# A change to a kernel

A Trainium2 kernel in Tile for eight cores. Each change is traced through the code before it is run; then its result is given, and at the end why.

## The inputs

From the reference program:

~~~python
kernel_name = 'mk_sandwich_d1_jaxref_r8_4f4f7a'
_drawn_inputs = setup_float32
def setup_float32(seed: int=0):
    np.random.seed(seed)
    _w = jnp.asarray
    def _L0_attn_setup():
        import jax, jax.numpy as jnp
        import numpy as np
        B, S, D = (4, 128, 128)
        H, M = (16, 64)
        HD = D // H
        key = jax.random.key(0)
        ks = jax.random.split(key, 8)
        return {'query': jax.random.normal(ks[0], (B, S, D), dtype=jnp.float32), 'w_qkv': jax.random.normal(ks[1], (3 * D, D), dtype=jnp.float32) * D ** (-0.5), 'b_qkv': jax.random.normal(ks[2], (3 * D,), dtype=jnp.float32) * 0.02, 'w_out': jax.random.normal(ks[3], (D, D), dtype=jnp.float32) * D ** (-0.5), 'b_out': jax.random.normal(ks[4], (D,), dtype=jnp.float32) * 0.02, 'freq_q': jax.random.normal(ks[5], (H, M, HD), dtype=jnp.float32), 'freq_k': jax.random.normal(ks[6], (H, M, HD), dtype=jnp.float32), 'freq_v': jax.random.normal(ks[7], (H, M, HD), dtype=jnp.float32)}
    _L0_attn_in = _L0_attn_setup()
    def _L0_ffn_setup():
        import jax, jax.numpy as jnp
        import numpy as np
        B, S, H, F, E, K = (2, 128, 128, 256, 8, 2)
        key = jax.random.key(0)
        ks = jax.random.split(key, 5)
        scale_h = 1.0 / np.sqrt(H)
        scale_f = 1.0 / np.sqrt(F)
        return {'inputs': jax.random.normal(ks[0], (B, S, H), dtype=jnp.float32), 'router_w': jax.random.normal(ks[1], (H, E), dtype=jnp.float32) * scale_h, 'w1': jax.random.normal(ks[2], (E, H, F), dtype=jnp.float32) * scale_h, 'w3': jax.random.normal(ks[3], (E, H, F), dtype=jnp.float32) * scale_h, 'w2': jax.random.normal(ks[4], (E, F, H), dtype=jnp.float32) * scale_f}
    _L0_ffn_in = _L0_ffn_setup()
    _d = {'L0_attn_query': _L0_attn_in['query'], 'L0_attn_w_qkv': _L0_attn_in['w_qkv'], 'L0_attn_b_qkv': _L0_attn_in['b_qkv'], 'L0_attn_w_out': _L0_attn_in['w_out'], 'L0_attn_b_out': _L0_attn_in['b_out'], 'L0_attn_freq_q': _L0_attn_in['freq_q'], 'L0_attn_freq_k': _L0_attn_in['freq_k'], 'L0_attn_freq_v': _L0_attn_in['freq_v'], 'L0_ffn_router_w': _L0_ffn_in['router_w'], 'L0_ffn_w1': _L0_ffn_in['w1'], 'L0_ffn_w3': _L0_ffn_in['w3'], 'L0_ffn_w2': _L0_ffn_in['w2']}
    _x0 = _d['L0_attn_query']
    _d['L0_attn_query'] = jax.random.normal(jax.random.fold_in(jax.random.key(0), 1), (8, 512, 128), dtype=_x0.dtype)
    del _x0
    return _d
def setup_float32(seed=0):
    import zlib
    import numpy as np
    out = dict(_drawn_inputs(seed))
    spreads = {}
    factors = {'L0_attn_b_out': 3.857}
    for name, (base, spread) in spreads.items():
        noise = np.random.default_rng([zlib.crc32(name.encode()), seed]).standard_normal(out[name].shape)
        drawn = base * np.exp(spread * noise) if base else spread * noise
        out[name] = jnp.asarray(drawn.astype(out[name].dtype))
    for name, factor in factors.items():
        out[name] = (out[name] * factor).astype(out[name].dtype)
    return out
def setup_inputs():
    return {k: jnp.asarray(v).astype(jnp.bfloat16) for k, v in setup_float32(0).items()}
~~~

## The kernel

This version passes the check below.

~~~python
from contextlib import ExitStack
import numpy as np
import ml_dtypes
from concourse import mybir
from concourse.libnrt import (
    PhysicalAddress,
    get_dma_mask_from_physical,
    logical_to_physical_core_id,
)
F32 = mybir.dt.float32
BF16 = mybir.dt.bfloat16
ALU = mybir.AluOpType
ACTF = mybir.ActivationFunctionType
AX = mybir.AxisListType
POOL = mybir.EngineType.Pool
SP = mybir.EngineType.SP
S, D, H, M, HD, E, FF = 512, 128, 16, 64, 8, 8, 256
EPS = 1e-5
def input_shard_spec():
    return {"L0_attn_query": (("core_a", "core_b", "hbm"), None, None)}
def _constants():
    t = np.arange(S)
    f = np.arange(M)
    ang = 2.0 * np.pi * ((t[:, None] * f[None, :]) % S) / S
    dft = np.concatenate([np.cos(ang), np.sin(ang)], axis=1)
    dft_p = dft.reshape(128, 4, 128)
    inv = np.ascontiguousarray(dft_p.transpose(2, 1, 0)).reshape(128, 512)
    blk = (np.arange(128)[:, None] // HD == np.arange(128)[None, :] // HD).astype(np.float32)
    c16 = np.concatenate([np.eye(128), np.eye(128) - 1.0 / 128], axis=1).astype(ml_dtypes.bfloat16)
    return (dft_p.reshape(128, 512).astype(np.float32), blk, inv.astype(np.float32),
            inv.astype(ml_dtypes.bfloat16), c16)
def kernel(tc, ins, outs):
    nc = tc.nc
    V, A, P, PE, SY = nc.vector, nc.scalar, nc.gpsimd, nc.tensor, nc.sync
    x_d = ins["L0_attn_query"]
    out_d = outs[0]
    np_dft, np_blk, np_d32, np_d16, np_c16 = _constants()
    dft_d = nc.inline_tensor(np_dft, name="k_dft")
    blk_d = nc.inline_tensor(np_blk, name="k_blk")
    d32_d = nc.inline_tensor(np_d32, name="k_d32")
    d16_d = nc.inline_tensor(np_d16, name="k_d16")
    c16_d = nc.inline_tensor(np_c16, name="k_c16")
    with (
        tc.sbuf_pool(name="sb", bufs=1) as sb,
        tc.sbuf_pool(name="work", bufs=4) as wk,
        tc.psum_pool(name="ps", bufs=1) as ps,
    ):
        _n = [0]
        def T(shape, dt=F32, name=None):
            _n[0] += 1
            return sb.tile(list(shape), dt, name=name or f"t{_n[0]}")
        def PS(tag):
            _n[0] += 1
            return ps.tile([128, 512], F32, name=f"p{_n[0]}", tag=tag, bufs=2)
        recv = T([128, 8, 4, 128], BF16, "recv")
        with tc.manual_schedule(), ExitStack() as stack:
            _body(tc, nc, ins, x_d, out_d, dft_d, blk_d, d32_d, d16_d, c16_d, T, PS, wk, recv, stack)
def _body(tc, nc, ins, x_d, out_d, dft_d, blk_d, d32_d, d16_d, c16_d, T, PS, wk, recv, stack):
    V, A, P, PE, SY = nc.vector, nc.scalar, nc.gpsimd, nc.tensor, nc.sync
    x = T([128, 4, 128], BF16, "x")
    SY.dma_start(out=x[:], in_=x_d[0].rearrange("(p c) d -> p c d", c=4))
    wq = T([128, 3, 128], BF16, "wq")
    SY.dma_start(out=wq[:], in_=ins["L0_attn_w_qkv"][:, :].rearrange("(j o) d -> o j d", j=3))
    c16 = T([128, 256], BF16, "c16")
    SY.dma_start(out=c16[:], in_=c16_d[:, :])
    dft = T([128, 4, 128], F32, "dft")
    SY.dma_start(out=dft[:], in_=dft_d[:, :].rearrange("p (c f) -> p c f", c=4))
    fr = T([128, 128], BF16, "fr")
    P.dma_start(out=fr[0:64].rearrange("m (h d) -> m h d", h=H), in_=ins["L0_attn_freq_q"][:, :, :].rearrange("h m d -> m h d"))
    P.dma_start(out=fr[64:128].rearrange("m (h d) -> m h d", h=H), in_=ins["L0_attn_freq_k"][:, :, :].rearrange("h m d -> m h d"))
    frv = T([128, 128], BF16, "frv")
    P.memset(frv[64:128], 0.0)
    P.dma_start(out=frv[0:64].rearrange("m (h d) -> m h d", h=H), in_=ins["L0_attn_freq_v"][:, :, :].rearrange("h m d -> m h d"))
    wo = T([128, 128], BF16, "wo")
    SY.dma_start(out=wo[:], in_=ins["L0_attn_w_out"][:, :])
    rw = T([128, 8], BF16, "rw")
    SY.dma_start(out=rw[:], in_=ins["L0_ffn_router_w"][:, :])
    bo = T([128, 128], BF16, "bo")
    V.memset(bo[:], 0.0)
    SY.dma_start(out=bo[:, 0:1], in_=ins["L0_attn_b_out"][:].rearrange("(p a) -> p a", a=1))
    bq = T([128, 384], BF16, "bq")
    V.memset(bq[:], 0.0)
    SY.dma_start(out=bq[0:1, :], in_=ins["L0_attn_b_qkv"][:].rearrange("(a p) -> a p", a=1))
    blk = T([128, 128], F32, "blk")
    SY.dma_start(out=blk[:], in_=blk_d[:, :])
    w1 = T([128, E, FF], BF16, "w1")
    w3 = T([128, E, FF], BF16, "w3")
    w2 = T([128, E, 2, 128], BF16, "w2")
    SY.dma_start(out=w2[:], in_=ins["L0_ffn_w2"][:, :, :].rearrange("e (p g) h -> p e g h", g=2))
    d16 = T([128, 4, 128], BF16, "d16")
    SY.dma_start(out=d16[:], in_=d16_d[:, :].rearrange("p (c f) -> p c f", c=4))
    d32 = T([128, 4, 128], F32, "d32")
    SY.dma_start(out=d32[:], in_=d32_d[:, :].rearrange("p (c f) -> p c f", c=4))
    SY.dma_start(out=w1[:], in_=ins["L0_ffn_w1"][:, :, :].rearrange("e h f -> h e f"))
    SY.dma_start(out=w3[:], in_=ins["L0_ffn_w3"][:, :, :].rearrange("e h f -> h e f"))
    ident, center = c16[:, 0:128], c16[:, 128:256]
    A.preload_act_table_set("natural_log_exp_and_others")
    wz = T([128, 512], BF16, "wz")
    V.memset(wz[:], 0.0)
    epst = T([128, 1], F32, "epst")
    V.memset(epst[:], EPS)
    mhalf = T([128, 4], F32, "mhalf")
    V.memset(mhalf[:], -0.5)
    prod = T([128, 2, 65], F32, "prod")
    V.memset(prod[:], 0.0)
    e512 = T([128, 128], BF16, "e512")
    V.memset(e512[:], 0.0)
    V.memset(e512[0:1, 0:1], 512.0)
    def warm(n, cols=512, tag="c"):
        t = PS(tag)
        for _ in range(n):
            PE.matmul(t[:, 0:cols], wz[:, 0:128], wz[:, 0:cols], start=True, stop=True)
    warm(5)
    s1 = T([128, 4])
    V.reduce_sum(s1[:], x[:], axis=AX.X)
    q1 = T([128, 4])
    junk = T([128, 4, 128], BF16, "junk")
    for c in range(3):
        A.activation(junk[:, c], x[:, c], ACTF.Square, accum_out=q1[:, c:c + 1])
    V.scalar_tensor_tensor(junk[:, 3], x[:, 3], 1.0, x[:, 3], ALU.mult, ALU.mult, accum_out=q1[:, 3:4])
    nm2 = T([128, 4])
    V.scalar_tensor_tensor(nm2[:], s1[:], -1.0 / 16384, s1[:], ALU.mult, ALU.mult)
    var1 = T([128, 4], F32, "var1")
    V.scalar_tensor_tensor(var1[:], q1[:], 1.0 / 128, nm2[:], ALU.mult, ALU.add)
    lnv = T([128, 4])
    A.activation(lnv[:], var1[:], ACTF.Ln, bias=epst[:])
    r1 = T([128, 4], F32, "r1")
    A.activation(r1[:], lnv[:], ACTF.Exp, scale=-0.5)
    wt_ps = PS("g")
    for j in range(3):
        PE.matmul(wt_ps[:, j * 128:(j + 1) * 128], wq[:, j], ident, start=True, stop=True)
    mean = T([128, 4], F32, "mean")
    V.tensor_scalar(mean[:], s1[:], 1.0 / 128, None, ALU.mult)
    wtb = T([128, 384], BF16, "wtb")
    V.tensor_copy(wtb[:], wt_ps[:, 0:384])
    xc = T([128, 4, 128], F32, "xc")
    P.tensor_tensor(xc[:], x[:], mean[:].unsqueeze(2).to_broadcast([128, 4, 128]), ALU.subtract)
    hident = T([128, 128], BF16, "hident")
    P.tensor_scalar(hident[:], ident, 0.5, None, ALU.mult)
    xt_ps = PS("y")
    for c in range(4):
        PE.matmul(xt_ps[:, c * 128:(c + 1) * 128], x[:, c], ident, start=True, stop=True)
    warm(1)
    wj_ps = PS("g")
    PE.matmul(wj_ps[:, 0:384], center, wtb[:], start=True, stop=True)
    xh = T([128, 4, 128], F32, "xh")
    for c in (0, 1):
        V.tensor_scalar(xh[:, c], x[:, c], r1[:, c:c + 1], None, ALU.mult)
    for c in (2, 3):
        A.activation(xh[:, c], x[:, c], ACTF.Identity, scale=r1[:, c:c + 1])
    xf_ps = PS("u")
    for i, c in enumerate((0, 2, 1, 3)):
        PE.matmul(xf_ps[:, 0:128], xh[:, c], dft[:, c], start=(i == 0), stop=(i == 3))
    wt = T([128, 384], F32, "wt")
    A.copy(wt[:, 0:256], wj_ps[:, 0:256])
    A.copy(wt[:, 256:384], wj_ps[:, 256:384])
    xt = T([128, 512], BF16, "xt")
    A.copy(xt[:], xt_ps[:])
    xf = T([128, 128], F32, "xf")
    V.tensor_copy(xf[:], xf_ps[:, 0:128])
    f_ps = PS("g")
    PE.matmul(f_ps[:, 0:128], fr[:], ident, start=True, stop=True)
    PE.matmul(f_ps[:, 128:192], frv[:], ident[:, 0:64], start=True, stop=True)
    rwc_ps = PS("y")
    PE.matmul(rwc_ps[:, 0:8], center, rw[:], start=True, stop=True)
    wo_ps = PS("c")
    PE.matmul(wo_ps[:, 0:128], wo[:], center, start=True, stop=True)
    PE.matmul(wo_ps[:, 144:272], bo[:], center, start=True, stop=True)
    woc = T([128, 128], BF16, "woc")
    boc = T([128, 128], F32, "boc")
    A.copy(woc[:], wo_ps[:, 0:128])
    A.copy(boc[:], wo_ps[:, 144:272])
    ft = T([128, 192], F32, "ft")
    V.tensor_copy(ft[:], f_ps[:, 0:192])
    gqk = T([128, 64], F32, "gqk")
    V.tensor_tensor(gqk[:], ft[:, 0:64], ft[:, 64:128], ALU.mult)
    w2s = T([128, 16], F32, "w2s")
    w2mf = T([128, 16], F32, "w2mf")
    w2c = T([128, E, 2, 128], BF16, "w2c")
    w2f = w2[:].rearrange("p e g h -> p (e g) h")
    w2cf = w2c[:].rearrange("p e g h -> p (e g) h")
    junk3 = T([128, 128], BF16, "junk3")
    def w2sum_act(a, b):
        for k in range(a, b):
            A.activation(junk3[:], w2f[:, k], ACTF.Identity, scale=1.0 / 128, accum_out=w2mf[:, k:k + 1])
    def w2sum_dve(a, b):
        V.reduce_sum(w2s[:, a:b], w2f[:, a:b], axis=AX.X)
        V.tensor_scalar(w2mf[:, a:b], w2s[:, a:b], 1.0 / 128, None, ALU.mult)
    def w2sub(a, b):
        P.tensor_tensor(w2cf[:, a:b], w2f[:, a:b], w2mf[:, a:b].unsqueeze(2).to_broadcast([128, b - a, 128]), ALU.subtract)
    def bias(j, tag):
        t = PS(tag)
        PE.matmul(t[:, 0:128], bq[:, j * 128:(j + 1) * 128], e512[:], start=True, stop=False)
        return t
    def project(j, t):
        PE.matmul(t[:, 0:128], wt[:, j * 128:(j + 1) * 128], xf[:], start=False, stop=True)
        return t[:, 0:128].rearrange("p (r f) -> p r f", r=2)
    kb, qb, vb = bias(1, "u"), bias(0, "g"), bias(2, "c")
    k_ps = project(1, kb)
    q_ps = project(0, qb)
    v_ps = project(2, vb)
    kg = T([128, 2, 64], F32, "kg")
    V.tensor_tensor(kg[:], k_ps, gqk[:].unsqueeze(1).to_broadcast([128, 2, 64]), ALU.mult)
    rwc_hi = T([128, 8], BF16, "rwc_hi")
    V.tensor_copy(rwc_hi[:], rwc_ps[:, 0:8])
    V.tensor_tensor(prod[:, :, 0:64], q_ps, kg[:], ALU.mult)
    rwc_lo = T([128, 8], BF16, "rwc_lo")
    V.tensor_tensor(rwc_lo[:], rwc_ps[:, 0:8], rwc_hi[:], ALU.subtract)
    sc_ps = PS("u")
    PE.matmul(sc_ps[:, 0:65], blk[:], prod[:, 0], start=True, stop=False)
    PE.matmul(sc_ps[:, 0:65], blk[:], prod[:, 1], start=False, stop=True)
    PE.matmul(wo_ps[:, 128:136], wo[:], rwc_hi[:], start=True, stop=False)
    PE.matmul(wo_ps[:, 128:136], wo[:], rwc_lo[:], start=False, stop=True)
    PE.matmul(wo_ps[:, 272:280], bo[:], rwc_hi[:], start=True, stop=False)
    PE.matmul(wo_ps[:, 272:280], bo[:], rwc_lo[:], start=False, stop=True)
    w2sum_act(0, 4)
    w2sum_dve(9, 12)
    nmx = T([128, 1], F32, "nmx")
    V.reduce_max(nmx[:], sc_ps[:, 0:65], axis=AX.X, negate=True)
    ex = T([128, 65], F32, "ex")
    den0 = T([128, 1], F32, "den0")
    A.activation(ex[:], sc_ps[:, 0:65], ACTF.Exp, bias=nmx[:], accum_out=den0[:])
    xz_ps = PS("y")
    for c in range(4):
        PE.matmul(xz_ps[:, c * 8:c * 8 + 8], xt[:, c * 128:(c + 1) * 128], rwc_hi[:], start=True, stop=False)
        PE.matmul(xz_ps[:, c * 8:c * 8 + 8], xt[:, c * 128:(c + 1) * 128], rwc_lo[:], start=False, stop=True)
    warm(20, 128, "y")
    we = T([128, 8], F32, "we")
    V.tensor_copy(we[:], wo_ps[:, 128:136])
    bext = T([128, 8], F32, "bext")
    V.tensor_copy(bext[:], wo_ps[:, 272:280])
    vf = T([128, 2, 64], F32, "vf")
    V.tensor_tensor(vf[:], v_ps, ft[:, 128:192].unsqueeze(1).to_broadcast([128, 2, 64]), ALU.mult)
    den = T([128, 1], F32, "den")
    V.scalar_tensor_tensor(den[:], ex[:, 64:65], float(S - M - 1), den0[:], ALU.mult, ALU.add)
    xz = T([128, 4, 8], F32, "xz")
    V.tensor_copy(xz[:].rearrange("p c e -> p (c e)"), xz_ps[:, 0:32])
    rden = T([128, 1], F32, "rden")
    V.reciprocal(rden[:], den[:])
    o16 = T([128, 2, 64], BF16, "o16")
    o32 = T([128, 2, 64], F32, "o32")
    exb = ex[:, 0:64].unsqueeze(1).to_broadcast([128, 2, 64])
    V.scalar_tensor_tensor(o16[:], exb, rden[:], vf[:], ALU.mult, ALU.mult)
    V.scalar_tensor_tensor(o32[:], exb, rden[:], vf[:], ALU.mult, ALU.mult)
    w2sum_act(4, 9)
    w2sub(0, 4)
    w2sub(4, 8)
    w2sub(8, 12)
    ow_ps = PS("u")
    PE.matmul(ow_ps[:, 0:128], o16[:].rearrange("p r f -> p (r f)"), woc[:], start=True, stop=True)
    oe_ps = PS("u")
    PE.matmul(oe_ps[:, 0:8], o32[:].rearrange("p r f -> p (r f)"), we[:], start=True, stop=True)
    ow = T([128, 128], BF16, "ow")
    V.tensor_tensor(ow[:], ow_ps[:, 0:128], boc[:], ALU.add)
    a_ps = [PS("y"), PS("y")]
    for c in range(4):
        PE.matmul(a_ps[c % 2][:, (c // 2) * 128:(c // 2) * 128 + 128], d16[:, c], ow[:], start=True, stop=True)
    oe = T([128, 8], F32, "oe")
    V.tensor_tensor(oe[:], oe_ps[:, 0:8], bext[:], ALU.add)
    az_ps = [PS("u"), PS("u")]
    for c in range(4):
        PE.matmul(az_ps[c // 2][:, (c % 2) * 8:(c % 2) * 8 + 8], d32[:, c], oe[:], start=True, stop=True)
    def a_c(c):
        return a_ps[c % 2][:, (c // 2) * 128:(c // 2) * 128 + 128]
    cc = stack.enter_context(tc.collective(replica_groups=[list(range(8))], shared_outs=[recv[:]], sems=2))
    vp1 = T([128, 4], F32, "vp1")
    V.tensor_scalar(vp1[:], var1[:], 1.0 + EPS, None, ALU.add)
    qa = T([128, 4], F32, "qa")
    sxa = T([128, 4], F32, "sxa")
    ra = T([128, 4], F32, "ra")
    r2 = T([128, 4], F32, "r2")
    ln_ = T([128, 4])
    junk2 = T([128, 4, 128], BF16, "junk2")
    hA, hB = slice(0, 2), slice(2, 4)
    t1, t2, v2 = T([128, 4]), T([128, 4]), T([128, 4])
    z, z2, mx, dd, dr, sel, th = (T([128, 4, 8]) for _ in range(7))
    sm = T([128, 4])
    comb = T([128, 4, 8], BF16, "comb")
    x1c = T([128, 4, 128], BF16, "x1c")
    dg = T([128, 4, 128], BF16, "dg")
    xT = T([128, 512], BF16, "xT")
    def sq(c):
        A.activation(junk[:, c], a_c(c), ACTF.Square, accum_out=qa[:, c:c + 1])
    def sx(c):
        V.scalar_tensor_tensor(junk2[:, c], a_c(c), 1.0 / 64, x[:, c], ALU.mult, ALU.mult, accum_out=sxa[:, c:c + 1])
    def var2(h, k):
        if k == 0:
            V.scalar_tensor_tensor(t1[:, h], ra[:, h], -EPS, sxa[:, h], ALU.mult, ALU.add)
        elif k == 1:
            V.tensor_tensor(t2[:, h], t1[:, h], ra[:, h], ALU.mult)
        else:
            V.tensor_tensor(v2[:, h], t2[:, h], vp1[:, h], ALU.add)
    def residual(c):
        V.scalar_tensor_tensor(x1c[:, c], a_c(c), ra[:, c:c + 1], xc[:, c], ALU.mult, ALU.add)
    def diag(c):
        V.tensor_scalar(dg[:, c], ident, r2[:, c:c + 1], None, ALU.mult)
    def transpose(cs, tag):
        t = PS(tag)
        for i, c in enumerate(cs):
            PE.matmul(t[:, i * 128:(i + 1) * 128], x1c[:, c], dg[:, c], start=True, stop=True)
        return t
    def zed(h, k):
        if k == 0:
            V.tensor_tensor(z[:, h], az_ps[h.start // 2][:, 0:16].rearrange("p (c e) -> p c e", c=2),
                            ra[:, h].unsqueeze(2).to_broadcast([128, 2, 8]), ALU.mult)
        else:
            V.tensor_tensor(z2[:, h], z[:, h], xz[:, h], ALU.add)
    def top2(h):
        for c in range(h.start, h.stop):
            V.max(mx[:, c], z2[:, c])
        V.tensor_tensor(sm[:, h], mx[:, h, 0], mx[:, h, 1], ALU.add)
        V.tensor_tensor(sel[:, h], z2[:, h], mx[:, h, 1:2].to_broadcast([128, 2, 8]), ALU.is_ge)
        V.scalar_tensor_tensor(dd[:, h], z2[:, h], 2.0, sm[:, h].unsqueeze(2).to_broadcast([128, 2, 8]), ALU.mult, ALU.subtract)
    def scaled(h):
        V.tensor_tensor(dr[:, h], dd[:, h], r2[:, h].unsqueeze(2).to_broadcast([128, 2, 8]), ALU.mult)
    def tanh(h):
        A.activation(th[:, h], dr[:, h], ACTF.Tanh, scale=0.5)
    def combine(h):
        V.scalar_tensor_tensor(comb[:, h], th[:, h], 1.0, sel[:, h], ALU.add, ALU.mult)
    sq(0)
    sx(1)
    sq(1)
    sx(0)
    A.activation(ln_[:, hA], qa[:, hA], ACTF.Ln, bias=epst[:], scale=1.0 / 128)
    A.activation(ra[:, hA], ln_[:, hA], ACTF.Exp, scale=-0.5)
    sq(2)
    sq(3)
    w2sum_dve(12, 16)
    w2sub(12, 16)
    var2(hA, 0)
    zed(hA, 0)
    var2(hA, 1)
    zed(hA, 1)
    var2(hA, 2)
    A.activation(ln_[:, hA], v2[:, hA], ACTF.Ln)
    A.activation(r2[:, hA], ln_[:, hA], ACTF.Exp, scale=-0.5)
    A.preload_act_table(ACTF.Silu)
    qe = T([128, 4])
    residual(0)
    residual(1)
    warm(12, 256)
    diag(0)
    diag(1)
    xtA = transpose((0, 1), "g")
    top2(hA)
    V.tensor_copy(xT[:, 0:256], xtA[:, 0:256])
    scaled(hA)
    tanh(hA)
    V.tensor_scalar(qe[:, hB], qa[:, hB], 1.0 / 128, EPS, ALU.mult, ALU.add)
    P.tensor_tensor(ra[:, hB], qe[:, hB], mhalf[:, 0:2], ALU.pow)
    sx(3)
    combine(hA)
    sx(2)
    var2(hB, 0)
    zed(hB, 0)
    var2(hB, 1)
    zed(hB, 1)
    var2(hB, 2)
    P.tensor_tensor(r2[:, hB], v2[:, hB], mhalf[:, 0:2], ALU.pow)
    top2(hB)
    xs = T([128, E, 512], BF16, "xs")
    sgs, hhs, cbps = {}, {}, {}
    y_ps = {}
    def G(i):
        hf, e = divmod(i, E)
        g_ps = PS("g")
        for f2 in range(2):
            PE.matmul(g_ps[:, f2 * 256:f2 * 256 + 256], w1[:, e, f2::2], xT[:, hf * 256:hf * 256 + 256], start=True, stop=True)
        sgs[i] = wk.tile([128, 512], BF16, name=f"sg{i}", tag="sg", bufs=12)
        A.activation(sgs[i][:], g_ps[:], ACTF.Silu)
    def CB(p):
        hf, q = divmod(p, 4)
        t = PS("c")
        for k in range(2):
            for c in range(2):
                PE.matmul(t[:, k * 256 + c * 128:k * 256 + c * 128 + 128],
                          comb[:, 2 * hf + c, 2 * q + k:2 * q + k + 1].to_broadcast([128, 128]), hident[:], start=True, stop=True)
        cbps[p] = t
    def XS(p, direct=False):
        hf, q = divmod(p, 4)
        src = cbps.pop(p)[:]
        if direct:
            for k in range(2):
                V.tensor_tensor(xs[:, 2 * q + k, hf * 256:hf * 256 + 256], src[:, k * 256:k * 256 + 256],
                                xT[:, hf * 256:hf * 256 + 256], ALU.mult)
            return
        if not direct:
            cbs = wk.tile([128, 512], BF16, name=f"cbs{p}", tag="cbs", bufs=3)
            A.copy(cbs[:], src)
            src = cbs[:]
        o = xs[:, 2 * q:2 * q + 2, hf * 256:hf * 256 + 256]
        (V if direct else P).tensor_tensor(o, src.rearrange("p (e t) -> p e t", e=2),
                                           xT[:, hf * 256:hf * 256 + 256].unsqueeze(1).to_broadcast([128, 2, 256]), ALU.mult)
    def U(i):
        hf, e = divmod(i, E)
        u_ps = PS("u")
        for f2 in range(2):
            PE.matmul(u_ps[:, f2 * 256:f2 * 256 + 256], w3[:, e, f2::2], xs[:, e, hf * 256:hf * 256 + 256], start=True, stop=True)
        hhs[i] = wk.tile([128, 512], BF16, name=f"hh{i}", tag="hh", bufs=4)
        V.tensor_tensor(hhs[i][:], u_ps[:], sgs.pop(i)[:], ALU.mult)
    def W(i):
        hf, e = divmod(i, E)
        if e == 0:
            y = PS("y")
            PE.matmul(y[:, 0:256], wz[:, 0:128], wz[:, 0:256], start=True, stop=False)
            y_ps[hf] = [y[:, 0:128], y[:, 128:256]]
        hh = hhs.pop(i)
        for c in range(2):
            for f2 in range(2):
                PE.matmul(y_ps[hf][c], hh[:, f2 * 256 + c * 128:f2 * 256 + c * 128 + 128],
                          w2c[:, e, f2], start=False, stop=(e == E - 1 and f2 == 1 and c == 1))
    x1 = T([128, 4, 128], F32, "x1")
    def addmean(c):
        P.tensor_scalar(x1[:, c], x1c[:, c], mean[:, c:c + 1], None, ALU.add)
    qy = [T([128, 2], F32, f"qy{h}") for h in range(2)]
    ry = [T([128, 2], F32, f"ry{h}") for h in range(2)]
    def squares(hf):
        for c in range(2):
            A.activation(junk[:, c], y_ps[hf][c], ACTF.Square, accum_out=qy[hf][:, c:c + 1])
    def rstd_pow(hf):
        vy = T([128, 2], F32, f"vy{hf}")
        V.tensor_scalar(vy[:], qy[hf][:], 1.0 / 128, EPS, ALU.mult, ALU.add)
        P.tensor_tensor(ry[hf][:], vy[:], mhalf[:, 0:2], ALU.pow)
    def rstd_act(hf):
        ly = T([128, 2], F32, f"ly{hf}")
        A.activation(ly[:], qy[hf][:], ACTF.Ln, bias=epst[:], scale=1.0 / 128)
        A.activation(ry[hf][:], ly[:], ACTF.Exp, scale=-0.5)
    def output(hf, c):
        V.scalar_tensor_tensor(recv[:, 0, 2 * hf + c], y_ps[hf][c], ry[hf][:, c:c + 1],
                               x1[:, 2 * hf + c], ALU.mult, ALU.add)
    def gather(hf):
        half = slice(2 * hf, 2 * hf + 2)
        for arm in tc.SwitchCoreId([POOL, SP]):
            r = arm.logical % 8
            base = arm.logical - r
            phys = lambda lg: logical_to_physical_core_id(lg, arm.node_id_4, trn_type="TRN2")
            if r:
                dst = PhysicalAddress.from_phys(phys(base))
                cc.remote_dma(recv[:, r, half], recv[:, 0, half], remote_sem=cc.sems[hf],
                              pid=dst.pnc, routing_id=dst.rid,
                              dma_engine_mask=get_dma_mask_from_physical(phys(arm.logical), phys(base)))
            else:
                cc.wait_entry_barrier(synchronizes=[recv[:, 1:8, half]])
                total = sum(bin(get_dma_mask_from_physical(phys(base + k), phys(base))).count("1") for k in range(1, 8))
                cc.wait_inc(cc.sems[hf], total, acquire=[recv[:, 1:8, half]])
                SY.dma_start(out=out_d[:, :, :].rearrange("b (p c) d -> p b c d", c=4)[:, :, half], in_=recv[:, :, half])
    G(0)
    G(1)
    CB(0)
    CB(1)
    XS(0, direct=True)
    XS(1)
    residual(2)
    residual(3)
    diag(2)
    diag(3)
    scaled(hB)
    G(2)
    tanh(hB)
    for i in range(16):
        if i + 3 < 16:
            G(i + 3)
        if i % 2 == 0 and i // 2 + 2 < 8:
            CB(i // 2 + 2)
            XS(i // 2 + 2)
        U(i)
        if i == 0:
            addmean(0)
            addmean(1)
        if i == 1:
            combine(hB)
        if i == 2:
            xtB = transpose((2, 3), "g")
            A.copy(xT[:, 256:512], xtB[:, 0:256])
            addmean(2)
            addmean(3)
        if i > 1:
            W(i - 2)
        if i == 9:
            squares(0)
            rstd_pow(0)
        if i == 11:
            output(0, 0)
            output(0, 1)
        if i == 13:
            gather(0)
            A.preload_act_table_set("natural_log_exp_and_others")
    W(14)
    W(15)
    squares(1)
    rstd_act(1)
    output(1, 0)
    output(1, 1)
    gather(1)
~~~

## The check

Each version is built for the chip and then run in the instruction-level simulator with its race detector on. The run must end, and the outputs must be finite and agree with the reference within bounds. A version can fail by a data race, a semaphore race, a deadlock, NaN or inf, wrong values, a read of memory that it has not written, or a refusal by the build. The simulator fills memory that was never written with NaN and refuses most reads of bytes that still belong to an earlier tile. Tile gives a tile its slot at its first write; tiles of one tag take their slots in the order in which the code first writes them, while other ready work may be reordered; a deadlock over slots is found when the kernel is built. The race detector takes semaphore waits and drains, with what follows from them, as order. Queue order serves between TensorE's matmuls and transposes, except in the row-tile case below; on another engine it does not order a compute instruction's write after an earlier compute instruction's read, whatever the distance. It also counts as data races, when nothing orders them, two engines on one PSUM bank and 32-partition quadrant, reads included; two matmuls from different row tiles of one tiling mode into one bank and quadrant; and two Pool instructions in which different Q7 cores both read or both write the same 16 partitions, the cores being counted from each operand's start partition. A wait on an engine's compute instruction covers its earlier compute instructions. Most reads of SBUF or PSUM bytes last written under another tensor's name are refused, padding included.

## Change 1, to the kernel above

~~~diff
--- before.py
+++ after.py
@@ -376,8 +376,23 @@
                 PE.matmul(t[:, k * 256 + c * 128:k * 256 + c * 128 + 128],
                           comb[:, 2 * hf + c, 2 * q + k:2 * q + k + 1].to_broadcast([128, 128]), hident[:], start=True, stop=True)
         cbps[p] = t
+    cbd = T([128, E, 512], BF16, "cbd")
+    def spread(hf, e0):
+        cols = slice(hf * 256, hf * 256 + 256)
+        t = PS("c")
+        for c in range(2):
+            PE.matmul(t[:, c * 128:c * 128 + 128],
+                      comb[:, 2 * hf + c, :].unsqueeze(1).to_broadcast([128, 16, 8]), hident[:], start=True, stop=True)
+        ct = T([128, 256], BF16, f"combT{hf}")
+        A.copy(ct[:], t[:, 0:256])
+        SY.dma_start(out=cbd[:, e0:8, cols], in_=ct[e0:8, :].unsqueeze(0).to_broadcast([128, 8 - e0, 256]))
     def XS(p, direct=False):
         hf, q = divmod(p, 4)
+        if p not in cbps:
+            cols = slice(hf * 256, hf * 256 + 256)
+            P.tensor_tensor(xs[:, 2 * q:2 * q + 2, cols], cbd[:, 2 * q:2 * q + 2, cols],
+                            xT[:, cols].unsqueeze(1).to_broadcast([128, 2, 256]), ALU.mult)
+            return
         src = cbps.pop(p)[:]
         if direct:
             for k in range(2):
@@ -448,6 +463,7 @@
     G(1)
     CB(0)
     CB(1)
+    spread(0, 4)
     XS(0, direct=True)
     XS(1)
     residual(2)
@@ -461,7 +477,6 @@
         if i + 3 < 16:
             G(i + 3)
         if i % 2 == 0 and i // 2 + 2 < 8:
-            CB(i // 2 + 2)
             XS(i // 2 + 2)
         U(i)
         if i == 0:
@@ -469,6 +484,7 @@
             addmean(1)
         if i == 1:
             combine(hB)
+            spread(1, 0)
         if i == 2:
             xtB = transpose((2, 3), "g")
             A.copy(xT[:, 256:512], xtB[:, 0:256])
@@ -479,7 +495,7 @@
         if i == 9:
             squares(0)
             rstd_pow(0)
-        if i == 11:
+        if i == 10:
             output(0, 0)
             output(0, 1)
         if i == 13:
~~~

### Trace

1. The hunks in order.
 - Hunk 1 adds `cbd` ([128, 8, 512] BF16, 8192 B per partition) and `spread(hf, e0)`. `spread` takes one PSUM tile of tag "c" and runs two matmuls into its columns 0:256. It adds an SBUF tile `combT{hf}` ([128, 256] BF16, 512 B), one ScalarE copy and one SP DMA into `cbd[:, e0:8, cols]`.
 - In `XS`, a branch for `p not in cbps` multiplies `cbd` by `xT` on GpSimd.
 - Hunk 2 calls `spread(0, 4)` between `CB(1)` and `XS(0, direct=True)`.
 - Hunk 3 removes the looped `CB(i // 2 + 2)`.
 - Hunk 4 calls `spread(1, 0)` at i = 1, after `combine(hB)`.
 - Hunk 5 moves `output(0, 0)` and `output(0, 1)` from i = 11 to i = 10.

2. The matmul in `spread`. The stationary operand is `comb[:, 2 * hf + c, :].unsqueeze(1).to_broadcast([128, 16, 8])`: partitions in dim 0, then a step of 0 counted 16, then a step of 1 counted 8, so 128 columns. The moving operand `hident` is [128, 128]. Output row m, column n is 0.5 · comb[n, m % 8], so row e holds the weights of expert e over 128 tokens. Two c values fill columns 0:256. This is 1024 B of a 2 KiB bank, each half with its own `start=True` and no later accumulation. Clearing the bits of the first half loses no data. Values and operands are sound.

3. Tag "c" has `bufs=2`. `CB(0)` and `CB(1)` take both slots, and `spread(0, 4)` first writes a third tile while the reads of the first two stand later in the code. Can this lock? The third tile needs the slot of `CB(0)`, which is freed by the two VectorE multiplies of `XS(0, direct=True)`. Those need the `CB(0)` matmuls, already issued, and `xT[:, 0:256]`, copied from `xtA` earlier. They read nothing from `spread`. PE waits on VectorE and VectorE does not wait on the new PE work. The ScalarE order is copy of `ct`, then `cbs` of `XS(1)`; the first waits on PE, hence on VectorE `XS(0)`, with no return edge. No cycle is visible in the printed lines. How `manual_schedule` orders slot grants is not printed. At i = 1 `spread(1, 0)` takes a slot whose readers have already been issued.

4. The loop's `XS` trips. i = 0: `XS(2)`, hf 0, q 2, experts 4:6. i = 2: `XS(3)`, experts 6:8. Both lie inside `cbd[:, 4:8, 0:256]`, the destination of `spread(0, 4)`. i = 4, 6, 8, 10: `XS(4)` to `XS(7)`, hf 1, experts 0:8, columns 256:512, the destination of `spread(1, 0)` at i = 1. Every destination byte that is read is named by an earlier DMA. `XS(0)` and `XS(1)` still find entries 0 and 1 in `cbps`. The last, `XS(7)` at i = 10, precedes `U(14)`. Coverage on the destination side closes.

5. The GpSimd multiply in the new branch has `cbd`, `xT` and `xs`, all in SBUF, each [128, 2, 256] with partitions in dim 0. There is no PSUM operand, so on that count it is legal for that engine.

6. The DMA source: `in_=ct[e0:8, :].unsqueeze(0).to_broadcast([128, 8 - e0, 256])`. `ct` is an SBUF tile, so `ct[4:8, :]` starts with a partition dim of count 4 and then 256 elements. `unsqueeze(0)` puts a new dim in front and the broadcast gives it count 128, step 0. The pattern is dim 0 = step 0 × 128, dim 1 = one whole partition row × 4, dim 2 = step 1 × 256. Does dim 1 reach partitions 4, 5, 6, 7? The Trainium skill's DMA page states that an SBUF-side pattern whose non-leading dim steps whole partitions builds and runs but mis-addresses: the partition comes from dim 0 only, and later steps run on inside that partition's row. The exemption there is for a destination walked through a shape register, and this is a plain source.

7. That rule with numbers. For `spread(0, 4)` the start is partition 4 and dim 0 never leaves it. A row of `ct` is 256 elements, 512 B. Index 0 of dim 1 reads bytes 0:512 of `combT0` in partition 4, which is expert 4 and correct. Indices 1, 2 and 3 read bytes 512:1024, 1024:1536 and 1536:2048 counted from the start of `combT0`, all past its 512 B row. For `spread(1, 0)` the start is partition 0, and indices 1 to 7 run from 512 to 4096 B, again past the tile. A wider allocated row pitch would not help, since index 1 would still start at the end of that row.

8. Who owns those bytes? `combT0` has only 512 B per partition, and its only writer is `A.copy(ct[:], t[:, 0:256])`. The bytes after it belong to another tile, to padding, or to nothing. The DMA page says of a run past the tensor's end that the bytes come from whatever is allocated after it in that partition. The check refuses most reads of bytes last written under another name, padding included, and fills unwritten bytes with NaN. No printed line writes bytes 512:2048 under the name `combT0`. The access therefore reads foreign or unwritten memory, and experts 5, 6 and 7 of half 0 would not receive their weights.

9. Could DRAM-style addressing rescue it? A broadcast source may repeat elements, and a DRAM source could step whole rows in a later dim. The older loads rearrange the DRAM side and keep partitions leading on SBUF, for example `fr[0:64].rearrange("m (h d) -> m h d", h=H)`. Only a simulator that follows flat partition indexing would deliver the intended rows.

10. Hunk 5. `W(7)` runs at i = 9 and is the last to accumulate into half 0. `squares(0)` and `rstd_pow(0)` follow in the same trip, so `ry[0]` exists before `output(0, ·)` at i = 10. `W(8)` at i = 10 takes the other "y" slot, so the bank being read is not rewritten. `x1` is written at i = 0 and i = 2. `gather(0)` still stands at i = 13. This closes.

11. Space grows by 8192 + 512 + 512 = 9216 B per partition. The large tiles (`recv`, `xs` at 8 KiB each, four weight tiles at 4 KiB each, `sg` 12 KiB, `hh` 4 KiB, `cbs` 3 KiB) leave a wide margin below about 208 KiB.

12. Weighing. Slots, coverage, operand legality and the moved output close on the printed lines. The broadcast DMA does not: its partition step sits in dim 1 behind a zero-step dim 0, so by the stated addressing it leaves `combT0` on every schedule, first in `spread(0, 4)`. Build refusal is less likely because the skill says such a pattern builds. Wrong values would be the result if the foreign read were not refused. The forecast is an out-of-tile read, with doubt only over how the simulator addresses that source.

Verdict before the run: it reads memory that it has not written, or goes out of bounds (chance of passing: 33 in 100).

### Result

The version was refused by the build.

~~~text
AssertionError: matmul: the stationary operand (lhsT) lowers to [[32, 128], [0, 16], [1, 8]], which must be a [K, M] pattern with exactly one free dimension (got 3 dims including the partition dim); slice or rearrange lhsT so its free dims merge (the compiler back end: "RHS AP can only have one free dimension")
~~~

## Trying a fix

The build refuses a matmul whose stationary operand lowers to [[32, 128], [0, 16], [1, 8]]. That is the added `comb[:, 2 * hf + c, :].unsqueeze(1).to_broadcast([128, 16, 8])`: 32 elements per `comb` row, 16 repeats, 8 experts. Steps 0 and 1 cannot merge, so two free dimensions remain where one is allowed. The repair has to supply one free dimension. The plain [128, 8] slice does, giving one output row per expert, which is all the DMA reads. Behind this stands the fault of steps 6 to 8, cured by one DMA per expert with the partition fixed in dim 0. `spread(0, 4)` also takes a third "c" tile before `XS(0, direct=True)` is written; placing it after that reader frees the slot in code order.

~~~diff
--- before.py
+++ after.py
@@ -382,9 +382,10 @@
         t = PS("c")
         for c in range(2):
-            PE.matmul(t[:, c * 128:c * 128 + 128],
-                      comb[:, 2 * hf + c, :].unsqueeze(1).to_broadcast([128, 16, 8]), hident[:], start=True, stop=True)
-        ct = T([128, 256], BF16, f"combT{hf}")
-        A.copy(ct[:], t[:, 0:256])
-        SY.dma_start(out=cbd[:, e0:8, cols], in_=ct[e0:8, :].unsqueeze(0).to_broadcast([128, 8 - e0, 256]))
+            PE.matmul(t[0:8, c * 128:c * 128 + 128],
+                      comb[:, 2 * hf + c, :], hident[:], start=True, stop=True)
+        ct = T([8, 256], BF16, f"combT{hf}")
+        A.copy(ct[:], t[0:8, 0:256])
+        for e in range(e0, 8):
+            SY.dma_start(out=cbd[:, e, cols], in_=ct[e:e + 1, :].to_broadcast([128, 256]))
     def XS(p, direct=False):
         hf, q = divmod(p, 4)
@@ -464,6 +465,6 @@
     CB(0)
     CB(1)
+    XS(0, direct=True)
     spread(0, 4)
-    XS(0, direct=True)
     XS(1)
     residual(2)
~~~

The stationary operand becomes [[32, 128], [1, 8]], one free dimension, and rows 0 to 7 hold the experts. Each of the 12 DMAs reads one 512 B row inside `combT`, repeated to 128 partitions, so no byte outside the tile is touched. The "c" slots are free in code order. The main new risk is that a zero step in the partition dim of an SBUF DMA source is refused or handled differently; nothing printed uses one. The rest closes. Chance of passing: 72 in 100.

The patched version was refused by the build.

~~~text
AssertionError: AP partition dimension must have nonzero step
ant_traceback:   File "test.py", line 546, in test_kernel
_ret = kernel(tc, ins, outs)
File "kernel.py", line 57, in kernel
_body(tc, nc, ins, x_d, out_d, dft_d, blk_d, d32_d, d16_d, c16_d, T, PS, wk, recv, stack)
File "kernel.py", line 468, in _body
spread(0, 4)
File "kernel.py", line 389, in spread
SY.dma_start(out=cbd[:, e, cols], in_=ct[e:e + 1, :].to_broadcast([128, 256]))
I-466:  SP DMACopy wait:S[Activation_88]>=34 wait:S[DMAHW6_88]>=16 out=[sym_ap(cbd_433)] in=[sym_ap(combT0_464)] queue=qSPDynamicHW mode=Copy oob_is_err=True cce_op=AluOpType.bypass single_packet=False ant_dge_precooked=False  update:S[DMAHW6_88]+=16 layer=timed_kernel
~~~

### A second try, on top of the first

The first fault is gone: the traceback is past the matmuls, at line 389 in `spread(0, 4)`. The first patch fell short in its DMA source. `ct[e:e + 1, :].to_broadcast([128, 256])` turns the partition dim into step 0, count 128, and the build wants a nonzero step there. The original `unsqueeze(0)` also put a zero step in front, so it could not serve either. This repair fills 128 partitions from one row with real partition steps on both sides. One DMA per expert places row e in partition 0 of `cbd`. Then seven DMAs copy `cbd[0:n]` to `cbd[n:2 * n]` for n = 1, 2, 4 up to 64, so 1 partition becomes 128. Each reads and writes disjoint partitions, and both sides have equal shapes.

~~~diff
--- before.py
+++ after.py
@@ -387,5 +387,7 @@
         A.copy(ct[:], t[0:8, 0:256])
         for e in range(e0, 8):
-            SY.dma_start(out=cbd[:, e, cols], in_=ct[e:e + 1, :].to_broadcast([128, 256]))
+            SY.dma_start(out=cbd[0:1, e, cols], in_=ct[e:e + 1, :])
+        for n in (1, 2, 4, 8, 16, 32, 64):
+            SY.dma_start(out=cbd[n:2 * n, e0:8, cols], in_=cbd[0:n, e0:8, cols])
     def XS(p, direct=False):
         hf, q = divmod(p, 4)
~~~

No access pattern in `spread` has a zero step any more, every source stays inside its tile, and every byte of `cbd` that `XS` reads is written. The 11 DMAs of half 0 and 15 of half 1 form chains that Tile orders by semaphore, and nothing they wait for depends on them. What remains is a fault that the refusal hid, in the collective, the moved output or the GpSimd multiplies. These closed in the trace, so passing is likely. Chance of passing: 84 in 100.

The patched version passed the check.

The run confirms that the build accepts the operand and the doubling copies; the patched version was not run on a chip. Moving `spread(0, 4)` behind `XS(0, direct=True)` was not tested alone. One broadcast DMA per half becomes a chain of dependent copies. The first forecast's "nothing printed uses one" is false: the change's own DMA source had a zero step in dim 0. In the second, "These closed in the trace" overstates: the trace did not examine the collective.

## Why change 1 failed

The rule that decides comes from the message: the stationary operand must be a [K, M] pattern with exactly one free dimension. Two dims that each count more than one merge only when the outer step equals the inner step times the inner count, so a zero step over eight contiguous elements stays apart.

Before the change, `comb[...].to_broadcast([128, 128])` in `CB` was safe because it repeats a single element: one free dim of step 0.

The first try's run adds a second rule: the partition dim of an access pattern needs a nonzero step.

On a chip. The build refuses this version, so no program exists and nothing reaches a chip.

The trace in hindsight. Step 2 went wrong. It wrote the operand out as "a step of 0 counted 16, then a step of 1 counted 8, so 128 columns" and closed with "Values and operands are sound". It counted columns and did not ask whether a stationary operand may have two free dims. `o16[:].rearrange("p r f -> p (r f)")`, flattened before its matmul, and the single-element broadcast in `CB` marked the new operand as the odd one.

Steps 6 to 8 rightly suspected the DMA source, but looked only at the partition step in dim 1. The zero step in dim 0, which step 6 wrote down, is itself against the build's rule, as the first try's DMA showed. The original DMA was never reached, so the forecast read outside the tile stays untested. Step 12 repeated the error of step 2 in counting operand legality among the points that close, and its reason for discounting a refusal concerned the DMA alone. The patched version leaves neither pattern in `spread`.

To carry over. When a change feeds a matmul a broadcast, sliced or rearranged stationary operand, write its pattern as [step, count] pairs and check that the free dims merge into one; a zero step over a contiguous run of several elements does not. In an on-chip access pattern, such as a DMA source in SBUF, check also that the partition dim has a nonzero step.
